# A change to a kernel

A Trainium2 kernel in raw Bass. Each change is traced through the code before it is run; then its result is given, and at the end why.

## The inputs

From the reference program:

~~~python
kernel_name = 'mk_conv_preact_d2_conv_nchw384_r4_29048f'
_drawn_inputs = setup_inputs
def setup_inputs(seed: int=0):
    np.random.seed(seed)
    _w = jnp.asarray
    def _rec_inputs():
        import jax
        import jax.numpy as jnp
        _gk = jax.random.key(seed)
        x = -0.0002221 + 1 * jax.random.normal(jax.random.fold_in(_gk, 1), (4, 96, 32, 32), jnp.float32)
        return x
    x = _rec_inputs()
    def _L0_conv_setup():
        import jax, jax.numpy as jnp
        import numpy as np
        NUM_HEADS = 8
        EPS = 1e-12
        def _l2norm(t):
            n = jnp.sqrt(jnp.sum(t * t, axis=-1, keepdims=True))
            return t / jnp.maximum(n, EPS)
        key = jax.random.key(seed)
        ks = jax.random.split(key, 4)
        c = 96
        x = jax.random.normal(ks[0], (4, c, 32, 32), dtype=jnp.float32)
        qkv_w = jax.random.normal(ks[1], (3 * c, c), dtype=jnp.float32) * (1.0 / np.sqrt(c))
        proj_w = jax.random.normal(ks[2], (c, c), dtype=jnp.float32) * (1.0 / np.sqrt(c))
        proj_b = jax.random.normal(ks[3], (c,), dtype=jnp.float32) * 0.01
        temperature = jnp.ones((NUM_HEADS, 1, 1), dtype=jnp.float32)
        return {'x': x, 'qkv_w': qkv_w, 'proj_w': proj_w, 'proj_b': proj_b, 'temperature': temperature}
    _L0_conv_all = _L0_conv_setup()
    _L0_conv_in = {k: v for k, v in _L0_conv_all.items() if k in ('qkv_w', 'proj_w', 'proj_b', 'temperature')}
    del _L0_conv_all
    def _L1_conv_setup():
        import jax, jax.numpy as jnp
        import numpy as np
        B, DIM, H, W = (2, 96, 64, 64)
        HID = DIM * 1
        P = 8
        key = jax.random.key(seed)
        k0, k1, k2, k3, k4 = jax.random.split(key, 5)
        x = jax.random.normal(k0, (B, DIM, H, W), jnp.float32)
        fft_filter = jax.random.normal(k1, (HID, P, P // 2 + 1), jnp.float32)
        w_in = jax.random.normal(k2, (HID, DIM), jnp.float32) * (1.0 / np.sqrt(DIM))
        w_dw = jax.random.normal(k3, (HID, 1, 3, 3), jnp.float32) * (1.0 / 3.0)
        w_out = jax.random.normal(k4, (DIM, HID // 2), jnp.float32) * (1.0 / np.sqrt(HID // 2))
        return {'x': x, 'fft_filter': fft_filter, 'w_in': w_in, 'w_dw': w_dw, 'w_out': w_out}
    _L1_conv_all = _L1_conv_setup()
    _L1_conv_in = {k: v for k, v in _L1_conv_all.items() if k in ('fft_filter', 'w_in', 'w_dw', 'w_out')}
    del _L1_conv_all
    return {'x': x, 'L0_conv_qkv_w': _L0_conv_in['qkv_w'], 'L0_conv_proj_w': _L0_conv_in['proj_w'], 'L0_conv_proj_b': _L0_conv_in['proj_b'], 'L0_conv_temperature': _L0_conv_in['temperature'], 'L1_conv_fft_filter': _L1_conv_in['fft_filter'], 'L1_conv_w_in': _L1_conv_in['w_in'], 'L1_conv_w_dw': _L1_conv_in['w_dw'], 'L1_conv_w_out': _L1_conv_in['w_out']}
def setup_inputs(seed=0):
    import zlib
    import numpy as np
    out = dict(_drawn_inputs(seed))
    spreads = {'L0_conv_temperature': (1.0, 0.6)}
    factors = {'L0_conv_proj_b': 6.22}
    for name, (base, spread) in spreads.items():
        noise = np.random.default_rng([zlib.crc32(name.encode()), seed]).standard_normal(out[name].shape)
        drawn = base * np.exp(spread * noise) if base else spread * noise
        out[name] = jnp.asarray(drawn.astype(out[name].dtype))
    for name, factor in factors.items():
        out[name] = (out[name] * factor).astype(out[name].dtype)
    return out
~~~

## The kernel

This version passes the check below. Lines that stand in the diff are not repeated here, as marked.

~~~python
import math
from contextlib import ExitStack
import numpy as np
import concourse.bass as bass
from concourse import mybir
ALU = mybir.AluOpType
ACT = mybir.ActivationFunctionType
AX = mybir.AxisListType
F32 = mybir.dt.float32
B, C, H, W = 4, 96, 32, 32
PIX = H * W
HEADS = 8
HD = C // HEADS
GROUP = C // 32
EPS = 1e-5
L2_EPS = 1e-12
P = 8
FREQ = P * P
HALF = PIX // 2
# ... lines 20 to 27 stand in the diff
def frequencies():
    own = [(0, 0), (0, 4), (4, 0), (4, 4)]
    pairs = [(ky, kx) for kx in (1, 2, 3) for ky in range(P)] + [(ky, kx) for kx in (0, 4) for ky in (1, 2, 3)]
    return own, pairs
def basis():
    own, pairs = frequencies()
    y, x = np.meshgrid(np.arange(P), np.arange(P), indexing="ij")
    waves, back = [], []
    for ky, kx in own:
        waves.append(np.cos(2 * math.pi * (ky * y + kx * x) / P))
        back.append(1 / FREQ)
    for ky, kx in pairs:
        for wave in (np.cos, np.sin):
            waves.append(wave(2 * math.pi * (ky * y + kx * x) / P))
            back.append(2 / FREQ)
    return np.stack([w.ravel() for w in waves], 1), np.array(back)
def both_patches(block):
    out = np.zeros((2 * FREQ, 2 * FREQ), np.float32)
    out[:FREQ, :FREQ] = block
    out[FREQ:, FREQ:] = block
    return out
def filter_selection():
    own, pairs = frequencies()
    keys = own + [k for k in pairs for _ in range(2)]
    out = np.zeros((P * (P // 2 + 1), 2 * FREQ), np.float32)
    for f, (ky, kx) in enumerate(keys):
        for row in {ky, (-ky) % P} if kx in (0, 4) else {ky}:
# ... lines 55 to 73 stand in the diff
    out[0, ::FREQ] = FREQ
    return out
def weave(chain, fill):
    out, done = [], 0
    for n, step in enumerate(chain):
        out.append(step)
        upto = (n + 1) * len(fill) // len(chain)
# ... lines 81 to 106 stand in the diff
    with ExitStack() as ctx:
        def sb(name, shape):
            return ctx.enter_context(nc.sbuf_tensor(name, shape, F32))
        def sem(name):
            return ctx.enter_context(nc.semaphore(name))
        X = sb("X", [C, B, PIX])
# ... lines 113 to 133 stand in the diff
        MEANW = sb("MEANW", [C, 1])
        POWER = sb("POWER", [C, 2])
        WARM = sb("WARM", [1, 2])
        BN = sb("BN", [C, B, 2, 6])
        MV = sb("MV", [C, B, 2])
        SG = sb("SG", [C, B, 2])
        ST = sb("ST", [C, B, 16])
        NEGVAR, VAR, RSTD, STD, SHIFT, MEANXN, BIAS, RQ, NMAX, SUM, RSUM, TT, NV2, V2E, R2 = (
            range(15))
        G = sb("G", [C, B, C])
        TK = sb("TK", [C, B, C])
        QQ = sb("QQ", [C, B, 2 * C])
        NRM = sb("NRM", [C, B, 2])
        RN = sb("RN", [C, B, 2])
        KL = sb("KL", [C, B, C])
        LM = sb("LM", [C, B, C])
        PR = sb("PR", [C, B, C])
        PJ = sb("PJ", [C, B, C])
        Q1 = sb("Q1", [C, B, C])
        A = sb("A", [C, B, C + 1])
        AT = sb("AT", [C, B, C])
        AGA = sb("AGA", [C, B, C])
        S2 = sb("S2", [C, B, 2])
        SG2 = sb("SG2", [C, B, 2])
        WI = sb("WI", [C, B, C])
        BT = sb("BT", [C + 1, B, C])
        def col(b, which):
            return ST[:, b, which:which + 1]
# ... lines 162 to 174 stand in the diff
        norm_set, rnorm_set, logit_set = sem("norm_set"), sem("rnorm_set"), sem("logit_set")
        kl_set, turned_sum = sem("kl_set"), sem("turned_sum")
        rq_set = sem("rq_set")
        exp_set, attn_set = sem("exp_set"), sem("attn_set")
        q1_sum, q1_set, m_sum, a_set = sem("q1_sum"), sem("q1_set"), sem("m_sum"), sem("a_set")
        ag_sum, aga_set, square_sum, s2_set = sem("ag_sum"), sem("aga_set"), sem("square_sum"), sem("s2_set")
        group2_sum, var2_set, rstd2_set, wi_set = sem("group2_sum"), sem("var2_set"), sem("rstd2_set"), sem("wi_set")
# ... lines 182 to 189 stand in the diff
        @block.sync
        def _(sp):
            sp.dma_start(X[:, 0, :], x[0]).then_inc(x_in[0], 16)
            sp.dma_start(CST[:, 0:K_EARLY], consts[:, 0:K_EARLY]).then_inc(early_in, 16)
# ... lines 194 to 211 stand in the diff
        @block.gpsimd
        def _(pool):
# ... lines 214 to 226 stand in the diff
                    pool.wait_ge(norm_set, b + 1)
                    nc.gpsimd.tensor_tensor(RN[:, b, :], NRM[:, b, :], POWER[:], ALU.pow).then_inc(rnorm_set, 1)
                elif step[0] == "group":
                    pool.wait_ge(var2_set, b + 1)
                    nc.gpsimd.tensor_tensor(col(b, R2), col(b, V2E), POWER[:, 0:1], ALU.pow).then_inc(rstd2_set, 1)
        @block.scalar
        def _(act):
            act.dma_start(WQK[:], wqkT).then_inc(weights_in, 16)
            act.dma_start(WV[:], wv).then_inc(weights_in, 16)
            act.dma_start(PRJ[:], projT).then_inc(weights_in, 16)
            act.dma_start(PB[:], proj_b).then_inc(weights_in, 16)
            act.dma_start(TEMP[:], temp).then_inc(weights_in, 16)
            act.dma_start(WIN[:], w_inT).then_inc(weights_in, 16)
            act.dma_start(CST[:, K_EARLY:K_ALL], consts[:, K_EARLY:K_ALL]).then_inc(late_in, 16)
            act.dma_start(FLT[:], filt).then_inc(late_in, 16)
            act.dma_start(DW[:], w_dw).then_inc(late_in, 16)
            act.dma_start(WOUT[:], w_outT).then_inc(late_in, 16)
            act.dma_start(XF[C:C + 1, :, :].rearrange("p b n -> p (b n)"), unit).then_inc(late_in, 16)
            act.wait_ge(pool_set, 1)
            nc.scalar.activation(WARM[:, 0:1], POWER[0:1, 0:1], ACT.Exp)
# ... lines 247 to 283 stand in the diff
            def then(ins):
                done[0] += 1
                ins.then_inc(v_done, 1)
                dve.wait_ge(v_done, done[0])
            v = nc.vector
            for step in ORDER:
                name, b = step[0], step[1]
                ps = CH[b % 2]
                if name == "stats":
                    dve.wait_ge(x_in[b], 16)
                    for h in range(2):
                        ins = v.bn_stats(BN[:, b, h, :], X[:, b, HALF * h:HALF * (h + 1)])
                        then(ins)
# ... lines 297 to 331 stand in the diff
                    v.tensor_tensor(QQ[:, b, :], WQK[:], ps[0:C, 0:2 * C], ALU.mult).then_inc(qk_set, 1)
                elif name == "logits":
                    dve.wait_ge(logit_sum, b + 1)
                    v.tensor_scalar(NRM[:, b, :], ps[0:C, 384:386], L2_EPS * L2_EPS, None,
                                    ALU.max).then_inc(norm_set, 1)
                    dve.wait_ge(rnorm_set, b + 1)
                    v.tensor_scalar(KL[:, b, :], ps[0:C, 192:192 + C], RN[:, b, 1:2], None,
                                    ALU.mult).then_inc(kl_set, 1)
                    v.tensor_tensor(col(b, RQ), RN[:, b, 0:1], TEMP[:], ALU.mult).then_inc(rq_set, 1)
                elif name == "softmax":
                    dve.wait_ge(turned_sum, b + 1)
                    dve.wait_ge(rq_set, b + 1)
                    then(v.scalar_tensor_tensor(LM[:, b, :], ps[0:C, 288:288 + C], col(b, RQ),
                                                CST[0:C, K_MASK:K_MASK + C], ALU.mult, ALU.add))
                    v.tensor_reduce(col(b, NMAX), LM[:, b, :], AX.X, ALU.max, negate=True).then_inc(logit_set, 1)
                elif name == "attend":
                    dve.wait_ge(exp_set, b + 1)
                    then(v.reciprocal(col(b, RSUM), col(b, SUM)))
                    v.tensor_scalar(PJ[:, b, :], PRJ[:], col(b, RSUM), None, ALU.mult).then_inc(attn_set, 1)
                    dve.wait_ge(q1_sum, b + 1)
# ... lines 352 to 357 stand in the diff
                                           ps[0:C, 96:96 + C], ALU.mult, ALU.add).then_inc(a_set, 1)
                elif name == "second":
                    dve.wait_ge(ag_sum, b + 1)
                    v.tensor_tensor(AGA[:, b, :], AT[:, b, :], ps[0:C, 288:288 + C], ALU.mult).then_inc(aga_set, 1)
                elif name == "square":
                    dve.wait_ge(square_sum, b + 1)
                    then(v.tensor_scalar(S2[:, b, 0:1], ps[0:C, 384:385], PB[:, 0:1], None, ALU.add))
                    then(v.tensor_tensor(col(b, TT), S2[:, b, 0:1], ps[0:C, 384:385], ALU.add))
                    v.scalar_tensor_tensor(S2[:, b, 1:2], col(b, TT), PB[:, 0:1], ps[0:C, 385:386],
                                           ALU.mult, ALU.add).then_inc(s2_set, 1)
                elif name == "group":
                    dve.wait_ge(group2_sum, b + 1)
                    then(v.tensor_copy(SG2[:, b, :], ps[0:C, 480:482]))
                    then(v.scalar_tensor_tensor(col(b, NV2), SG2[:, b, 0:1], SG2[:, b, 0:1], SG2[:, b, 1:2],
                                                ALU.mult, ALU.subtract))
                    v.tensor_scalar(col(b, V2E), col(b, NV2), -1.0, EPS, ALU.mult, ALU.add).then_inc(var2_set, 1)
                    v.tensor_scalar(A[:, b, C:C + 1], SG2[:, b, 0:1], -1.0, PB[:, 0:1],
                                    ALU.mult, ALU.add).then_inc(wi_set, 1)
                    dve.wait_ge(rstd2_set, b + 1)
                    v.tensor_scalar(WI[:, b, :], WIN[:], col(b, R2), None, ALU.mult).then_inc(wi_set, 1)
                elif name == "fold":
                    dve.wait_ge(bt_sum, b + 1)
                    v.tensor_copy(BT[:, b, :], ps[0:C + 1, 0:C]).then_inc(bt_set, 1)
                elif name == "filter":
                    h, n = step[2], through(V_STEPS, step)
# ... lines 383 to 403 stand in the diff
                return nc.tensor.matmul(o, lhsT, rhs, start=start, stop=stop)
            ident = CST[0:C, K_IDENT:K_IDENT + C]
            group = CST[0:C, K_GROUP:K_GROUP + C]
# ... lines 407 to 413 stand in the diff
                        pe.wait_ge(a_free, n - 2)
                    if name == "turn":
                        pe.wait_ge(xn_set, b + 1)
                        for s in range(STRIPS):
                            at = HALF * h + STRIP * s
                            ins = nc.tensor.transpose(bank[:, C * s:C * (s + 1)], XN[:, b, at:at + STRIP], ident)
                    elif name == "spec":
                        pe.wait_ge(a_free, through(A_STEPS, ("turn", b, h)))
                        if b == 0 and h == 0:
                            pe.wait_ge(late_in, 16 * 5)
# ... lines 424 to 451 stand in the diff
                        pe.wait_ge(weights_in, 16 * 6)
                        pe.wait_ge(pool_set, 3)
                    mm(ps[0:C, 0:2 * C], G[:, b, :], WQK[:]).then_inc(qk_sum, 1)
                elif name == "logits":
                    pe.wait_ge(qk_set, 2 * (b + 1))
                    mm(ps[0:C, 384:385], QQ[:, b, 0:C], ONES[:])
                    mm(ps[0:C, 385:386], QQ[:, b, C:2 * C], ONES[:])
                    mm(ps[0:C, 192:192 + C], TK[:, b, :], WQK[:, 0:C]).then_inc(logit_sum, 1)
                elif name == "softmax":
                    pe.wait_ge(kl_set, b + 1)
                    mm(ps[0:C, 288:288 + C], KL[:, b, :], ident).then_inc(turned_sum, 1)
                elif name == "attend":
                    pe.wait_ge(attn_set, b + 1)
                    mm(ps[0:C, 0:C], PR[:, b, :], PJ[:, b, :]).then_inc(q1_sum, 1)
                elif name == "mix":
                    pe.wait_ge(q1_set, b + 1)
                    mm(ps[0:C, 192:192 + C], WV[:], Q1[:, b, :])
                    mm(ps[0:C, 96:96 + C], Q1[:, b, :], WV[:]).then_inc(m_sum, 1)
                elif name == "second":
                    pe.wait_ge(a_set, 2 * (b + 1))
                    pe.wait_ge(mean_set, b + 1)
                    mm(ps[0:C, 384:385], AT[:, b, :], col(b, MEANXN))
                    mm(ps[0:C, 288:288 + C], G[:, b, :], AT[:, b, :]).then_inc(ag_sum, 1)
                elif name == "square":
                    pe.wait_ge(aga_set, b + 1)
                    mm(ps[0:C, 385:386], AGA[:, b, :], MEANW[:]).then_inc(square_sum, 1)
                elif name == "group":
                    pe.wait_ge(s2_set, b + 1)
                    mm(ps[0:C, 480:482], group, S2[:, b, :]).then_inc(group2_sum, 1)
                elif name == "fold":
                    pe.wait_ge(wi_set, 2 * (b + 1))
                    mm(ps[0:C + 1, 0:C], A[:, b, :], WI[:, b, :]).then_inc(bt_sum, 1)
                elif name == "filter":
                    h, n = step[2], through(V_STEPS, step)
                    pe.wait_ge(bt_set, b + 1)
                    pe.wait_ge(a_free, through(A_STEPS, ("spec", b, h)))
                    if n > 2:
                        pe.wait_ge(v_free, n - 2)
                    for s in range(STRIPS):
                        at = HALF * h + STRIP * s
# ... lines 492 to 535 stand in the diff
        "wqkT": qkv[:2 * C].T,
        "wv": qkv[2 * C:],
# ... lines 538 to 548 stand in the diff
    arrays = {f"in_{k}": np.ascontiguousarray(v) for k, v in arrays.items()}
    nc = bacc.Bacc("TRN2", target_bir_lowering=False, num_devices=1)
    args = [nc.dram_tensor(k, v.shape, mybir.dt.from_np(v.dtype), kind="ExternalInput").ap()
            for k, v in arrays.items()]
    out = nc.dram_tensor("out", [B, C, PIX], F32, kind="ExternalOutput").ap()
    build(nc, *args, out)
    r = run_bass_kernel_spmd(nc, [arrays], core_ids=[0])
    got = np.asarray(r.results[0]["out"])
    return got.reshape(B, C, 2, STRIPS, ROWS, P).transpose(0, 1, 2, 4, 3, 5).reshape(B, C, H, W)
~~~

## The check

Each version is built for the chip and then run in the instruction-level simulator with its race detector on. The run must end, and the outputs must be finite and agree with the reference within bounds. A version can fail by a data race, a semaphore race, a deadlock, NaN or inf, wrong values, a read of memory that it has not written, or a refusal by the build. The simulator fills memory that was never written with NaN and refuses most reads of bytes that still belong to an earlier tile.

## Change 1, to the kernel above

~~~diff
--- before.py
+++ after.py
@@ -20,8 +20,10 @@
 STRIP = 128
 STRIPS = HALF // STRIP
 GATED = C // 2
-BLK = 24
-NBLK = C // BLK
+GELU_AT = 64
+LANES = GELU_AT + GATED
+TAPS = 9
+PE_TAPS = (1, 1, 1, 1)
 PW = W + 2
 ROWS = H // 2
 MASKED = -1e30
@@ -55,19 +57,18 @@
             share = 0.5 if kx in (0, 4) and ky not in (0, 4) else 1.0
             out[row * (P // 2 + 1) + kx, f] = out[row * (P // 2 + 1) + kx, FREQ + f] = share
     return out
-K_IDENT, K_GROUP, K_MASK, K_DFT, K_BACK, K_SEL, K_EYE = 0, 96, 192, 288, 416, 544, 672
-K_EARLY = 192
-K_ALL = 704
+K_IDENT, K_GROUP, K_MASK, K_DFT, K_BACK, K_SEL = 0, 112, 208, 304, 432, 560
+K_EARLY = 208
+K_ALL = 688
 def constants():
     waves, back = basis()
     out = np.zeros((128, K_ALL), np.float32)
-    out[:C, K_IDENT:K_IDENT + C] = np.eye(C)
+    out[:LANES, K_IDENT:K_IDENT + LANES] = np.eye(LANES)
     out[:C, K_GROUP:K_GROUP + C] = np.kron(np.eye(C // GROUP), np.full((GROUP, GROUP), 1 / GROUP))
     out[:C, K_MASK:K_MASK + C] = MASKED * (1 - np.kron(np.eye(HEADS), np.ones((HD, HD))))
     out[:, K_DFT:K_DFT + 128] = both_patches(waves)
     out[:, K_BACK:K_BACK + 128] = both_patches((waves * back).T)
     out[:P * (P // 2 + 1), K_SEL:K_SEL + 128] = filter_selection()
-    out[:3 * BLK, K_EYE:K_EYE + BLK] = np.tile(np.eye(BLK), (3, 1))
     return out
 def unit_spectrum():
     out = np.zeros((1, B * PIX), np.float32)
@@ -81,26 +82,32 @@
         out += fill[done:upto]
         done = upto
     return out
+CHAIN = ("project", "logits", "softmax", "attend", "mix", "second", "square", "group", "fold")
 def make_order():
     def head(b):
-        return [("stats", b), ("norm", b), ("turn", b, 0), ("turn", b, 1), ("gram", b)]
-    def chain(b):
-        return [(s, b) for s in ("project", "logits", "softmax", "attend", "mix", "second", "square", "group", "fold")]
+        return [("turn", b, 0), ("turn", b, 1), ("gram", b)]
+    def chains(*images):
+        return [(s, b) for s in CHAIN for b in images]
     def spectrum(b):
         return [("spec", b, 0), ("spec", b, 1)]
     def front(b):
-        return [("filter", b, 0), ("filter", b, 1), ("back", b, 0), ("back", b, 1), ("shift", b)]
+        return [("filter", b, 0), ("filter", b, 1), ("back", b, 0), ("back", b, 1), ("conv", b)]
+    def taps(b):
+        return [("tap", b, t) for t in range(PE_TAPS[b], TAPS)]
     def rear(b):
-        return [("conv", b, 0), ("conv", b, 1), ("gate", b), ("final", b, 0), ("final", b, 1)]
-    order = head(0) + weave(chain(0), spectrum(0) + head(1) + spectrum(1))
-    order += weave(chain(1), front(0) + head(2) + spectrum(2))
-    order += weave(chain(2), front(1) + head(3) + spectrum(3) + rear(0))
-    order += weave(chain(3), front(2) + rear(1))
-    order += front(3)[:4] + rear(2) + front(3)[4:] + rear(3)
+        return [("gate", b), ("final", b, 0), ("final", b, 1)]
+    order = [("stats", 0), ("var", 0), ("norm", 0), ("stats", 1), ("var", 1), ("norm", 1)] + head(0)
+    order += [("stats", 2), ("var", 2), ("norm", 2)] + head(1) + [("setup", 0), ("stats", 3), ("var", 3), ("norm", 3)]
+    order += weave(chains(0, 1), spectrum(0) + head(2) + spectrum(1) + head(3) + spectrum(2))
+    order += weave(chains(2, 3), front(0) + taps(0)[:4] + front(1) + spectrum(3) + taps(0)[4:])
+    order += weave(taps(1), rear(0) + front(2))
+    order += weave(taps(2), rear(1) + front(3))
+    order += weave(taps(3), rear(2)) + rear(3)
     return order
 ORDER = make_order()
-A_STEPS = [s for s in ORDER if s[0] in ("turn", "spec", "back")]
-V_STEPS = [s for s in ORDER if s[0] in ("filter", "final")]
+A_STEPS = [s for s in ORDER if s[0] in ("turn", "spec", "back", "final")]
+V_STEPS = [s for s in ORDER if s[0] == "filter"]
+T_STEPS = [s for s in ORDER if s[0] == "tap"]
 def through(steps, step):
     return steps.index(step) + 1
 def build(nc, x, wqkT, wv, projT, proj_b, temp, filt, w_inT, w_outT, w_dw, consts, unit, out):
@@ -113,21 +120,21 @@
         XN = sb("XN", [C, B, PIX])
         XNT = sb("XNT", [STRIP, B, 2 * STRIPS, C])
         XF = sb("XF", [C + 1, B, PIX])
-        Z = sb("Z", [STRIP, B, 2 * STRIPS, C])
-        PAD = sb("PAD", [C, B, H + 2, PW])
-        SH = sb("SH", [3 * BLK, 2, NBLK, H, PW])
-        GE = sb("GE", [128, 2, HALF])
-        GT = sb("GT", [128, 2, HALF])
+        Z = sb("Z", [STRIP, B, 2 * STRIPS, LANES])
+        PAD = sb("PAD", [LANES, B, H + 2, PW])
+        ACC = sb("ACC", [LANES, B, PIX])
+        GE = sb("GE", [GATED, B, PIX])
+        GT = sb("GT", [GATED, B, PIX])
         CST = sb("CST", [128, K_ALL])
         WQK = sb("WQK", [C, 2 * C])
         WV = sb("WV", [C, C])
         PRJ = sb("PRJ", [C, C])
         WIN = sb("WIN", [C, C])
-        WOUT = sb("WOUT", [128, 2, C])
+        WOUT = sb("WOUT", [GATED, C])
         FLT = sb("FLT", [P * (P // 2 + 1), C])
         FREAL = sb("FREAL", [2 * FREQ, C])
-        DW = sb("DW", [3 * BLK, NBLK * 3])
-        DIAG = sb("DIAG", [3 * BLK, NBLK * 3, 32])
+        DW = sb("DW", [LANES, TAPS])
+        DIAG = sb("DIAG", [LANES, max(PE_TAPS), LANES])
         PB = sb("PB", [C, 1])
         TEMP = sb("TEMP", [C, 1])
         ONES = sb("ONES", [C, 1])
@@ -162,13 +169,14 @@
         CH = [ctx.enter_context(nc.psum_tensor(f"CH{i}", [128, 512], F32)) for i in range(2)]
         AB = [ctx.enter_context(nc.psum_tensor(f"AB{i}", [128, 512], F32)) for i in range(2)]
         VB = [ctx.enter_context(nc.psum_tensor(f"VB{i}", [128, 512], F32)) for i in range(2)]
-        CV = [ctx.enter_context(nc.psum_tensor(f"CV{i}", [128, 512], F32)) for i in range(2)]
+        CV = ctx.enter_context(nc.psum_tensor("CV", [128, 2, 512], F32))
         x_in = [sem(f"x_in{b}") for b in range(B)]
         early_in, weights_in, late_in = sem("early_in"), sem("weights_in"), sem("late_in")
         pool_set = sem("pool_set")
         diag_set, filter_sum, filter_set = sem("diag_set"), sem("filter_sum"), sem("filter_set")
         v_done = sem("v_done")
         stats_set, group_mean = sem("stats_set"), sem("group_mean")
+        shift_set, std_set, bias_set = sem("shift_set"), sem("std_set"), sem("bias_set")
         var_set, rstd_set, xn_set, mean_set = sem("var_set"), sem("rstd_set"), sem("xn_set"), sem("mean_set")
         gram_sum, gram_set = sem("gram_sum"), sem("gram_set")
         qk_sum, qk_set, logit_sum = sem("qk_sum"), sem("qk_set"), sem("logit_sum")
@@ -182,8 +190,7 @@
         bt_sum, bt_set = sem("bt_sum"), sem("bt_set")
         a_full, a_free = sem("a_full"), sem("a_free")
         v_full, v_free = sem("v_full"), sem("v_free")
-        shifted = [sem(f"shifted{b}") for b in range(B)]
-        conv_sum = [sem(f"conv_sum{i}") for i in range(2)]
+        conv_sum, tap_set = sem("conv_sum"), sem("tap_set")
         gelu_set, gate_set = sem("gelu_set"), sem("gate_set")
         stored = sem("stored")
         block = ctx.enter_context(nc.Block())
@@ -194,18 +201,9 @@
             for b in range(1, B):
                 sp.dma_start(X[:, b, :], x[b]).then_inc(x_in[b], 16)
             for step in ORDER:
-                if step[0] == "shift":
-                    b = step[1]
-                    sp.wait_ge(a_free, through(A_STEPS, ("back", b, 1)))
-                    if b >= 2:
-                        sp.wait_ge(conv_sum[1], b - 1)
-                    for dy in range(3):
-                        for k in range(NBLK):
-                            sp.dma_start(SH[BLK * dy:BLK * (dy + 1), b % 2, k, :, :],
-                                         PAD[BLK * k:BLK * (k + 1), b, dy:dy + H, :]).then_inc(shifted[b], 16)
-                elif step[0] == "final":
+                if step[0] == "final":
                     _, b, h = step
-                    sp.wait_ge(v_free, through(V_STEPS, step))
+                    sp.wait_ge(a_free, through(A_STEPS, step))
                     sp.dma_start(out[b][:, HALF * h:HALF * (h + 1)],
                                  X[:, b, HALF * h:HALF * (h + 1)]).then_inc(stored, 16)
             sp.wait_ge(stored, 16 * 2 * B)
@@ -214,13 +212,15 @@
             nc.gpsimd.memset(POWER[:], -0.5).then_inc(pool_set, 1)
             nc.gpsimd.memset(ONES[:], 1.0).then_inc(pool_set, 1)
             nc.gpsimd.memset(MEANW[:], 1.0 / PIX).then_inc(pool_set, 1)
+            nc.gpsimd.memset(Z[:, :, :, GATED:GELU_AT].rearrange("p b s z -> p (b s) z"),
+                             0.0).then_inc(pool_set, 1)
             nc.gpsimd.memset(PAD[:, :, 0::H + 1, :], 0.0).then_inc(pool_set, 1)
             nc.gpsimd.memset(PAD[:, :, 1:H + 1, 0::PW - 1], 0.0).then_inc(pool_set, 1)
             pool.wait_ge(pool_set, 2)
             nc.gpsimd.tensor_tensor(WARM[:, 1:2], ONES[0:1, 0:1], POWER[0:1, 0:1], ALU.pow)
             for step in ORDER:
                 b = step[1]
-                if step[0] == "norm":
+                if step[0] == "var":
                     pool.wait_ge(var_set, b + 1)
                     nc.gpsimd.tensor_tensor(col(b, RSTD), col(b, VAR), POWER[:, 0:1], ALU.pow).then_inc(rstd_set, 1)
                 elif step[0] == "logits":
@@ -247,37 +247,37 @@
             n = 0
             for step in ORDER:
                 b = step[1]
-                if step[0] in ("turn", "spec", "back"):
+                if step[0] in ("turn", "spec", "back", "final"):
                     h = step[2]
                     bank = AB[n % 2]
                     n += 1
                     act.wait_ge(a_full, n)
+                    bias, func = 0.0, ACT.Copy
                     if step[0] == "turn":
                         dst = XNT[:, b, STRIPS * h:STRIPS * (h + 1), :]
                         src = bank[:, 0:STRIPS * C].rearrange("p (s c) -> p s c", c=C)
                     elif step[0] == "spec":
                         dst, src = XF[0:C, b, HALF * h:HALF * (h + 1)], bank[0:C, :]
+                    elif step[0] == "back":
+                        if b == 0 and h == 0:
+                            act.wait_ge(pool_set, 6)
+                        dst = PAD[:, b, 1 + ROWS * h:1 + ROWS * (h + 1), 1:1 + W]
+                        src = bank[0:LANES, :].rearrange("c (y x) -> c y x", x=W)
                     else:
-                        if n <= len(A_STEPS) and b == 0 and h == 0:
-                            act.wait_ge(pool_set, 5)
-                        dst = PAD[:, b, 1 + ROWS * h:1 + ROWS * (h + 1), 1:1 + W].rearrange(
-                            "c y (s x) -> c s y x", x=P)
-                        src = bank[0:C, :].rearrange("c (s y x) -> c s y x", s=STRIPS, x=P)
-                    if step[0] == "back":
-                        for s in range(STRIPS):
-                            ins = nc.scalar.activation(dst[:, s], src[:, s], ACT.Copy)
-                        ins.then_inc(a_free, 1)
-                    else:
-                        nc.scalar.activation(dst, src, ACT.Copy).then_inc(a_free, 1)
+                        dst, src = X[:, b, HALF * h:HALF * (h + 1)], bank[0:C, :]
+                        bias, func = col(b, BIAS), ACT.Identity
+                    nc.scalar.activation(dst, src, func, bias=bias).then_inc(a_free, 1)
+                elif step[0] == "norm":
+                    act.wait_ge(shift_set, b + 1)
+                    nc.scalar.activation(XN[:, b, :], X[:, b, :], ACT.Identity, bias=col(b, SHIFT),
+                                         scale=col(b, RSTD)).then_inc(xn_set, 1)
                 elif step[0] == "softmax":
                     act.wait_ge(logit_set, b + 1)
                     nc.scalar.activation(PR[:, b, :], LM[:, b, :], ACT.Exp, bias=col(b, NMAX),
                                          accum_out=col(b, SUM)).then_inc(exp_set, 1)
                 elif step[0] == "gate":
-                    act.wait_ge(conv_sum[0], b + 1)
-                    if b >= 2:
-                        act.wait_ge(gate_set, b - 1)
-                    nc.scalar.activation(GE[:, b % 2, :], CV[0][:, :], ACT.Gelu).then_inc(gelu_set, 1)
+                    act.wait_ge(tap_set, through(T_STEPS, ("tap", b, TAPS - 1)))
+                    nc.scalar.activation(GE[:, b, :], ACC[GELU_AT:LANES, b, :], ACT.Gelu).then_inc(gelu_set, 1)
         @block.vector
         def _(dve):
             done = [0]
@@ -297,35 +297,33 @@
                     then(v.bn_aggr(MV[:, b, :], BN[:, b, :, :].rearrange("p h s -> p (h s)")))
                     v.scalar_tensor_tensor(MV[:, b, 1:2], MV[:, b, 0:1], MV[:, b, 0:1], MV[:, b, 1:2],
                                            ALU.mult, ALU.add).then_inc(stats_set, 1)
-                elif name == "norm":
+                elif name == "var":
                     dve.wait_ge(group_mean, b + 1)
-                    then(v.tensor_copy(SG[:, b, :], ps[0:C, 480:482]))
+                    then(v.tensor_copy(SG[:, b, :], CV[0:C, 1, 2 * b:2 * b + 2]))
                     then(v.scalar_tensor_tensor(col(b, NEGVAR), SG[:, b, 0:1], SG[:, b, 0:1], SG[:, b, 1:2],
                                                 ALU.mult, ALU.subtract))
                     v.tensor_scalar(col(b, VAR), col(b, NEGVAR), -1.0, EPS, ALU.mult, ALU.add).then_inc(var_set, 1)
-                    if b == 0:
-                        dve.wait_ge(weights_in, 16 * 6)
-                    v.tensor_tensor(col(b, BIAS), SG[:, b, 0:1], PB[:], ALU.add)
+                elif name == "norm":
                     dve.wait_ge(rstd_set, b + 1)
-                    v.tensor_tensor(col(b, STD), col(b, VAR), col(b, RSTD), ALU.mult)
-                    then(v.scalar_tensor_tensor(col(b, SHIFT), SG[:, b, 0:1], -1.0, col(b, RSTD),
-                                                ALU.mult, ALU.mult))
-                    v.tensor_scalar(XN[:, b, :], X[:, b, :], col(b, RSTD), col(b, SHIFT),
-                                    ALU.mult, ALU.add).then_inc(xn_set, 1)
+                    v.scalar_tensor_tensor(col(b, SHIFT), SG[:, b, 0:1], -1.0, col(b, RSTD),
+                                           ALU.mult, ALU.mult).then_inc(shift_set, 1)
+                    dve.wait_ge(shift_set, b + 1)
                     v.tensor_scalar(col(b, MEANXN), MV[:, b, 0:1], col(b, RSTD), col(b, SHIFT),
                                     ALU.mult, ALU.add).then_inc(mean_set, 1)
+                    v.tensor_tensor(col(b, STD), col(b, VAR), col(b, RSTD), ALU.mult).then_inc(std_set, 1)
+                elif name == "setup":
+                    dve.wait_ge(filter_sum, 1)
+                    v.tensor_copy(FREAL[:], CV[:, 0, 0:C]).then_inc(filter_set, 1)
+                    dve.wait_ge(late_in, 16 * 5)
+                    for t in range(max(PE_TAPS)):
+                        v.tensor_scalar(DIAG[:, t, :], CST[0:LANES, K_IDENT:K_IDENT + LANES], DW[:, t:t + 1],
+                                        None, ALU.mult).then_inc(diag_set, 1)
                 elif name == "gram":
                     dve.wait_ge(gram_sum, b + 1)
                     v.tensor_copy(G[:, b, :], ps[0:C, 0:C]).then_inc(gram_set, 1)
                     if b == 0:
-                        dve.wait_ge(filter_sum, 1)
-                        v.tensor_copy(FREAL[:], CV[0][:, 0:C]).then_inc(filter_set, 1)
-                        dve.wait_ge(late_in, 16 * 5)
-                        v.tensor_tensor(DIAG[:],
-                                        CST[0:3 * BLK, K_EYE:K_EYE + 32].unsqueeze(1).broadcast_to(
-                                            [3 * BLK, NBLK * 3, 32]),
-                                        DW[:].unsqueeze(2).broadcast_to([3 * BLK, NBLK * 3, 32]),
-                                        ALU.mult).then_inc(diag_set, 1)
+                        dve.wait_ge(weights_in, 16 * 6)
+                    v.tensor_tensor(col(b, BIAS), SG[:, b, 0:1], PB[:], ALU.add).then_inc(bias_set, 1)
                 elif name == "project":
                     dve.wait_ge(qk_sum, b + 1)
                     v.tensor_copy(TK[:, b, :], ps[0:C, C:2 * C]).then_inc(qk_set, 1)
@@ -352,6 +350,7 @@
                     v.tensor_copy(Q1[:, b, :], ps[0:C, 0:C]).then_inc(q1_set, 1)
                 elif name == "mix":
                     dve.wait_ge(m_sum, b + 1)
+                    dve.wait_ge(std_set, b + 1)
                     v.scalar_tensor_tensor(AT[:, b, :], CST[0:C, K_IDENT:K_IDENT + C], col(b, STD),
                                            ps[0:C, 192:192 + C], ALU.mult, ALU.add).then_inc(a_set, 1)
                     v.scalar_tensor_tensor(A[:, b, 0:C], CST[0:C, K_IDENT:K_IDENT + C], col(b, STD),
@@ -383,21 +382,30 @@
                     dve.wait_ge(v_full, n)
                     if b == 0 and h == 0:
                         dve.wait_ge(filter_set, 1)
-                    v.tensor_tensor(Z[:, b, STRIPS * h:STRIPS * (h + 1), :],
-                                    VB[(n - 1) % 2][:, 0:STRIPS * C].rearrange("p (s c) -> p s c", c=C),
-                                    FREAL[:].unsqueeze(1).broadcast_to([2 * FREQ, STRIPS, C]),
-                                    ALU.mult).then_inc(v_free, 1)
+                    zs = Z[:, b, STRIPS * h:STRIPS * (h + 1), :]
+                    for first, at in ((0, 0), (GATED, GELU_AT)):
+                        ins = v.tensor_tensor(
+                            zs[:, :, at:at + GATED],
+                            VB[(n - 1) % 2][:, 0:STRIPS * C].rearrange("p (s c) -> p s c", c=C)[
+                                :, :, first:first + GATED],
+                            FREAL[:, first:first + GATED].unsqueeze(1).broadcast_to([2 * FREQ, STRIPS, GATED]),
+                            ALU.mult)
+                    ins.then_inc(v_free, 1)
+                elif name == "tap":
+                    t, n = step[2], through(T_STEPS, step)
+                    first = t == PE_TAPS[b]
+                    if first:
+                        dve.wait_ge(conv_sum, b + 1)
+                    else:
+                        dve.wait_ge(tap_set, through(T_STEPS, ("tap", b, t - 1)))
+                    acc = ACC[:, b, :].rearrange("c (y x) -> c y x", x=W)
+                    before = CV[0:LANES, :, :].rearrange("c h (y x) -> c (h y) x", x=W) if first else acc
+                    dy, dx = divmod(t, 3)
+                    v.scalar_tensor_tensor(acc, PAD[:, b, dy:dy + H, dx:dx + W], DW[:, t:t + 1], before,
+                                           ALU.mult, ALU.add).then_inc(tap_set, 1)
                 elif name == "gate":
                     dve.wait_ge(gelu_set, b + 1)
-                    dve.wait_ge(conv_sum[1], b + 1)
-                    if b >= 2:
-                        dve.wait_ge(v_full, through(V_STEPS, ("final", b - 2, 1)))
-                    v.tensor_tensor(GT[:, b % 2, :], GE[:, b % 2, :], CV[1][:, :], ALU.mult).then_inc(gate_set, 1)
-                elif name == "final":
-                    h, n = step[2], through(V_STEPS, step)
-                    dve.wait_ge(v_full, n)
-                    v.tensor_scalar(X[:, b, HALF * h:HALF * (h + 1)], VB[(n - 1) % 2][0:C, :],
-                                    col(b, BIAS), None, ALU.add).then_inc(v_free, 1)
+                    v.tensor_tensor(GT[:, b, :], GE[:, b, :], ACC[0:GATED, b, :], ALU.mult).then_inc(gate_set, 1)
         @block.tensor
         def _(pe):
             def mm(o, lhsT, rhs, start=True, stop=True):
@@ -407,7 +415,7 @@
             for step in ORDER:
                 name, b = step[0], step[1]
                 ps = CH[b % 2]
-                if name in ("turn", "spec", "back"):
+                if name in ("turn", "spec", "back", "final"):
                     h, n = step[2], through(A_STEPS, step)
                     bank = AB[(n - 1) % 2]
                     if n > 2:
@@ -424,28 +432,38 @@
                         for s in range(STRIPS):
                             ins = mm(bank[0:C, STRIP * s:STRIP * (s + 1)], XNT[:, b, STRIPS * h + s, :],
                                      CST[:, K_DFT:K_DFT + 128])
+                    elif name == "back":
+                        pe.wait_ge(v_free, through(V_STEPS, ("filter", b, h)))
+                        if b == 0 and h == 0:
+                            pe.wait_ge(pool_set, 4)
+                        rows = bank[0:LANES, :].rearrange("c (y s x) -> c s y x", s=STRIPS, x=P)
+                        for s in range(STRIPS):
+                            ins = mm(rows[:, s], Z[:, b, STRIPS * h + s, :], CST[:, K_BACK:K_BACK + 128])
                     else:
-                        pe.wait_ge(v_free, through(V_STEPS, ("filter", b, h)))
-                        for s in range(STRIPS):
-                            ins = mm(bank[0:C, STRIP * s:STRIP * (s + 1)], Z[:, b, STRIPS * h + s, :],
-                                     CST[:, K_BACK:K_BACK + 128])
+                        if b == 0 and h == 0:
+                            pe.wait_ge(bias_set, B)
+                        mm(bank[0:C, :], AT[:, b, :], XN[:, b, HALF * h:HALF * (h + 1)], stop=False)
+                        pe.wait_ge(gate_set, b + 1)
+                        ins = mm(bank[0:C, :], WOUT[:],
+                                 GT[:, b, :].rearrange("p (h y s x) -> p h s y x", h=2, y=ROWS, x=P)[:, h],
+                                 start=False)
                     ins.then_inc(a_full, 1)
                 elif name == "stats":
                     pe.wait_ge(stats_set, b + 1)
                     if b == 0:
                         pe.wait_ge(early_in, 16)
+                    mm(CV[0:C, 1, 2 * b:2 * b + 2], group, MV[:, b, :]).then_inc(group_mean, 1)
+                elif name == "gram":
+                    pe.wait_ge(a_free, through(A_STEPS, ("turn", b, 1)))
                     if b >= 2:
                         pe.wait_ge(bt_set, b - 1)
-                    mm(ps[0:C, 480:482], group, MV[:, b, :]).then_inc(group_mean, 1)
-                elif name == "gram":
-                    pe.wait_ge(a_free, through(A_STEPS, ("turn", b, 1)))
                     for s in range(2 * STRIPS):
                         ins = mm(ps[0:C, 0:C], XNT[:, b, s, :], XNT[:, b, s, :], start=(s == 0),
                                  stop=(s == 2 * STRIPS - 1))
                     ins.then_inc(gram_sum, 1)
-                    if b == 0:
-                        pe.wait_ge(late_in, 16 * 5)
-                        mm(CV[0][:, 0:C], CST[0:P * (P // 2 + 1), K_SEL:K_SEL + 128], FLT[:]).then_inc(filter_sum, 1)
+                elif name == "setup":
+                    pe.wait_ge(late_in, 16 * 5)
+                    mm(CV[:, 0, 0:C], CST[0:P * (P // 2 + 1), K_SEL:K_SEL + 128], FLT[:]).then_inc(filter_sum, 1)
                 elif name == "project":
                     pe.wait_ge(gram_set, b + 1)
                     if b == 0:
@@ -492,44 +510,30 @@
                         ins = mm(VB[(n - 1) % 2][:, C * s:C * (s + 1)], XF[:, b, at:at + STRIP], BT[:, b, :])
                     ins.then_inc(v_full, 1)
                 elif name == "conv":
-                    gate = step[2]
-                    if gate == 0:
-                        pe.wait_ge(shifted[b], 16 * 3 * NBLK)
-                        if b == 0:
-                            pe.wait_ge(diag_set, 1)
-                            pe.wait_ge(filter_set, 1)
-                        else:
-                            pe.wait_ge(gelu_set, b)
-                    elif b:
-                        pe.wait_ge(gate_set, b)
-                    for dx in range(3):
-                        for q in range(4):
-                            k, h = 2 * gate + q % 2, q // 2
-                            ins = mm(CV[gate][32 * q:32 * (q + 1), :], DIAG[:, 3 * k + dx, :],
-                                     SH[:, b % 2, k, ROWS * h:ROWS * (h + 1), dx:dx + W],
-                                     start=(dx == 0), stop=(dx == 2))
-                    ins.then_inc(conv_sum[gate], 1)
-                elif name == "final":
-                    h, n = step[2], through(V_STEPS, step)
-                    if n > 2:
-                        pe.wait_ge(v_free, n - 2)
-                    if b == 0 and h == 0:
-                        pe.wait_ge(late_in, 16 * 5)
-                    bank = VB[(n - 1) % 2]
-                    mm(bank[0:C, :], AT[:, b, :], XN[:, b, HALF * h:HALF * (h + 1)], stop=False)
-                    pe.wait_ge(gate_set, b + 1)
-                    mm(bank[0:C, :], WOUT[:, h, :],
-                       GT[:, b % 2, :].rearrange("p (y s x) -> p s y x", y=ROWS, x=P),
-                       start=False).then_inc(v_full, 1)
+                    pe.wait_ge(a_free, through(A_STEPS, ("back", b, 1)))
+                    if b == 0:
+                        pe.wait_ge(filter_set, 1)
+                        pe.wait_ge(var_set, B)
+                        pe.wait_ge(diag_set, max(PE_TAPS))
+                    else:
+                        pe.wait_ge(tap_set, through(T_STEPS, ("tap", b - 1, PE_TAPS[b - 1])))
+                    for h in range(2):
+                        for t in range(PE_TAPS[b]):
+                            dy, dx = divmod(t, 3)
+                            ins = mm(CV[0:LANES, h, :], DIAG[:, t, :],
+                                     PAD[:, b, ROWS * h + dy:ROWS * (h + 1) + dy, dx:dx + W],
+                                     start=(t == 0), stop=(t == PE_TAPS[b] - 1))
+                    ins.then_inc(conv_sum, 1)
 def kernel(**inputs):
     import concourse.bacc as bacc
     from concourse.bass_utils import run_bass_kernel_spmd
     f32 = np.float32
     qkv = np.asarray(inputs["L0_conv_qkv_w"])
     w_out = np.asarray(inputs["L1_conv_w_out"])
-    w_outT = np.zeros((2, 2, 32, 2, C), f32)
-    for h in range(2):
-        w_outT[h, :, :BLK, h, :] = w_out.T.reshape(2, BLK, C)
+    gates_first = np.r_[GATED:C, 0:GATED]
+    dw = np.zeros((LANES, TAPS), f32)
+    dw[:GATED] = np.asarray(inputs["L1_conv_w_dw"]).reshape(C, TAPS)[GATED:]
+    dw[GELU_AT:] = np.asarray(inputs["L1_conv_w_dw"]).reshape(C, TAPS)[:GATED]
     x = np.asarray(inputs["x"]).reshape(B, C, 2, ROWS, STRIPS, P).transpose(0, 1, 2, 4, 3, 5)
     arrays = {
         "x": x.reshape(B, C, PIX),
@@ -538,11 +542,10 @@
         "projT": np.asarray(inputs["L0_conv_proj_w"]).T,
         "proj_b": np.asarray(inputs["L0_conv_proj_b"]).reshape(C, 1),
         "temp": np.repeat(np.asarray(inputs["L0_conv_temperature"]).reshape(HEADS), HD).reshape(C, 1),
-        "filt": np.asarray(inputs["L1_conv_fft_filter"]).reshape(C, P * (P // 2 + 1)).T,
-        "w_inT": np.asarray(inputs["L1_conv_w_in"]).T,
-        "w_outT": w_outT.reshape(128, 2, C),
-        "w_dw": np.asarray(inputs["L1_conv_w_dw"]).reshape(NBLK, BLK, 3, 3).transpose(2, 1, 0, 3).reshape(
-            3 * BLK, NBLK * 3),
+        "filt": np.asarray(inputs["L1_conv_fft_filter"]).reshape(C, P * (P // 2 + 1)).T[:, gates_first],
+        "w_inT": np.asarray(inputs["L1_conv_w_in"]).T[:, gates_first],
+        "w_outT": w_out.T,
+        "w_dw": dw,
         "consts": constants(),
         "unit": unit_spectrum(),
     }
~~~

### Trace

1. Inventory of the diff, in order.
   - Constants: GELU_AT=64, LANES=64+48=112, TAPS=9, PE_TAPS all 1. CST is relaid: IDENT 0, GROUP 112, MASK 208, DFT 304, BACK 432, SEL 560, K_EARLY 208, K_ALL 688.
   - `make_order`: chains run in image pairs, there are new steps "var", "setup" and "tap", "final" moves to A_STEPS, and T_STEPS is new.
   - Buffers: Z, PAD, GE, GT, WOUT, DW and DIAG are reshaped, ACC is new, and SH is gone. CV becomes one PSUM tensor [128,2,512].
   - Semaphores: shift_set, std_set, bias_set and tap_set are new, conv_sum is single, and `shifted` is gone.
   - Sync: the shift DMAs are removed, and final waits on a_free.
   - Pool: one more memset, and RSTD moves to "var".
   - Scalar: norm, final and back are redone, and gate reads ACC.
   - Vector: var/norm/setup/gram are split, filter writes two halves, and taps are new.
   - Tensor: stats goes into CV bank 1, the `bt_set` wait now stands in gram, and back, final, setup and conv are redone.
   - Host: weights are permuted by gates_first.

2. Constants. IDENT takes columns 0..111, GROUP 112..207, MASK 208..303, DFT 304..431, BACK 432..559, SEL 560..687. The early DMA carries 0..207, which covers `group` and all of the identity. MASK is late, and DVE waits `late_in, 16 * 5` in setup, before any softmax. The five late DMAs are CST, FLT, DW, WOUT and XF.

3. Space. X, XN, XF, ACC, GE and GT take 6 x 16384 = 98304 bytes per partition. XNT is 12288, Z 14336, PAD 18496 and CST 2752, together 146176. Some fourteen [C,B,C] arrays of 1536 bytes, QQ at 3072 and small items bring it to roughly 172 KB, well below 208 KiB. PSUM has CH 2 + AB 2 + VB 2 + CV 2 = 8 banks.

4. Early statistics. Could PE write CV bank 1 for image 1 while DVE reads image 0's columns? PE waits `stats_set, b + 1`. DVE issues that increment after `then(v.tensor_copy(SG[:, b, :], CV[0:C, 1, 2 * b:2 * b + 2]))` of image 0 has completed. The accesses are ordered. The filter matmul is in CV bank 0, a different bank.

5. Norm. DVE waits `rstd_set`, writes SHIFT with `shift_set`, then waits it before reading. ScalarE waits `shift_set, b + 1`, and RSTD from Pool is ordered through DVE's wait. ACTIVATE accepts per-partition scale and bias pointers, as the Trainium skill's page "ScalarE: Activation LUTs" states. X's arrival is covered through x_in, stats and shift.

6. The order, by hand. The prefix is stats/var/norm 0, stats/var/norm 1, head(0), stats/var/norm 2, head(1), setup, stats/var/norm 3. Next comes `weave(chains(0, 1), spectrum(0) + head(2) + spectrum(1) + head(3) + spectrum(2))`.
   - The chain has 9 x 2 = 18 entries: project 0, project 1, logits 0, logits 1, softmax 0, softmax 1, attend 0, attend 1, mix 0, ..., group 1, fold 0, fold 1. Fold 0 is entry 17 of 18.
   - The fill has 2+3+2+3+2 = 12 entries: spec(0,0), spec(0,1), turn(2,0), turn(2,1), gram(2), and so on. Gram(2) is the fifth.
   - `upto = (n + 1) * len(fill) // len(chain)`. Entry 1 gives 0, entry 2 gives 1, entry 3 gives 2, entry 5 gives 3, entry 6 gives 4, entry 7 gives 84//18 = 4, entry 8 gives 96//18 = 5, entry 18 gives 12.
   - Gram(2) therefore follows attend 1, ahead of mix 0 and ahead of fold 0.

7. What does PE wait for in gram(2)? First `pe.wait_ge(a_free, through(A_STEPS, ("turn", b, 1)))`. A_STEPS up to there are turn 0 twice, turn 1 twice, spec 0 twice and turn 2 twice, so the value is 8. ScalarE reaches it, since xn_set for image 2 was produced in the prefix.
   Then, with `if b >= 2:`, comes `pe.wait_ge(bt_set, b - 1)`, which is bt_set >= 1 for b=2.

8. Who increments bt_set? The only line is in DVE's fold: `v.tensor_copy(BT[:, b, :], ps[0:C + 1, 0:C]).then_inc(bt_set, 1)`. It follows `dve.wait_ge(bt_sum, b + 1)`. The bt_sum increment comes from PE's fold: `mm(ps[0:C + 1, 0:C], A[:, b, :], WI[:, b, :]).then_inc(bt_sum, 1)`. PE walks ORDER in one stream, and fold 0 stands after gram(2) there. PE cannot reach the matmul that would release its own wait.
   DVE meanwhile passes attend 1, because q1_sum 2 came from PE's attend 1. It then stops at gram(2) on gram_sum >= 3, which PE never posts. ScalarE stops at the next spec, on a_full.

9. Could bt_set reach 1 by another route? The conv, filter and back hunks add no bt_set increment, and filter on PE only waits on it. No branch skips the wait for b=2. The old order placed head(2) in the weave after chain(0), so fold 0 came first there. The paired chains remove that property, while the wait protects CH0, which image 0's chain still uses.

10. Does anything earlier stop the build?
   - The back matmul writes `rows[:, s]`, 16 runs of 8 = 128 elements inside one AB bank, for 128 moving columns.
   - ACC[64:112] spans 48 partitions from 64 into GE at partition 0.
   - GT's view has dims s, y, x for N = 4 x 16 x 8 = 512.
   - The Z memset on Pool is in SBUF. Pool_set runs 1..6, and the waits at 4 and 6 match Z and PAD.

   No operand among these breaks a stated rule.

11. Later places, briefly.
   - Conv 0 waits filter_set, `var_set, B` and `diag_set, 1`, so the CV readers are finished. Conv b>0 waits the previous image's first tap, its only CV reader.
   - Taps chain through tap_set before each reuse of ACC.
   - Channel order agrees: w_in, filt and dw all put the second half first, GELU is taken on rows 64..111 (original channels 0..47), and w_out.T is [48,96].
   - BIAS reaches ScalarE through `bias_set, B`, PE and a_full.

   None of these is reached before the stall.

12. Weighing. One fault was found, and it holds on every schedule: PE waits at gram(2) for bt_set >= 1, which depends on PE's own later fold 0. Steps 4 and 5 show no unordered access before that point. The forecast is that the kernel hangs with PE, DVE and ScalarE all blocked, during the first woven section.

Verdict before the run: it deadlocks (chance of passing: 3 in 100).

### Result

The version deadlocked.

~~~text
DeadlockException: Deadlock detected!
simulate(): machine quiescent with 54 timeline(s) still parked — deadlock:
  core 0 I-152: parked on SemWait { wait: SyncWait { sync_type: semaphore, id: 148, ant_name: Some("a_full"), wait_mode: sem_ge_imm, wait_value: Some(9), wait_reg: None }, receive_overhead_ns: 8 }
  core 0 I-340: parked on SemWait { wait: SyncWait { sync_type: semaphore, id: 121, ant_name: Some("gram_sum"), wait_mode: sem_ge_imm, wait_value: Some(3), wait_reg: None }, receive_overhead_ns: 7 }
[cut]
~~~

## Trying a fix

Steps 6 to 8 found this fault. DVE parks on `gram_sum` at 3 and ScalarE on `a_full` at 9, since PE's gram(2) wants `bt_set` at 1 ahead of fold 0; gram(3) has the same slip with fold 1. Both grams must follow the folds.

~~~diff
--- before.py
+++ after.py
@@ -99,5 +99,6 @@
     order = [("stats", 0), ("var", 0), ("norm", 0), ("stats", 1), ("var", 1), ("norm", 1)] + head(0)
     order += [("stats", 2), ("var", 2), ("norm", 2)] + head(1) + [("setup", 0), ("stats", 3), ("var", 3), ("norm", 3)]
-    order += weave(chains(0, 1), spectrum(0) + head(2) + spectrum(1) + head(3) + spectrum(2))
+    order += weave(chains(0, 1), spectrum(0) + head(2)[:2] + spectrum(1) + head(3)[:2] + spectrum(2))
+    order += head(2)[2:] + head(3)[2:]
     order += weave(chains(2, 3), front(0) + taps(0)[:4] + front(1) + spectrum(3) + taps(0)[4:])
     order += weave(taps(1), rear(0) + front(2))
~~~

Gram(2) and gram(3) now stand after folds 0 and 1, so PE has issued the fold matmuls that `bt_set` at 1 and 2 depends on before it waits for them, and the wait still protects CH0 and CH1. The turns and spectra keep their relative order, so the `a_full` and `a_free` counts agree. All four grams precede final(0, 0), which needs `bias_set` at 4. What remains includes the conv, tap and gate code; its waits read as ordered and its channel order agrees. Chance of passing: 85 in 100.

The patched version passed the check.

The run confirms that gram(2) and gram(3) after both folds clear the stall, and that the conv, tap and gate code passes; the patched version was not run on a chip. The patch cures the fault. Gram(3) had to follow fold 1 in any case, because of its wait for `bt_set` at 2. Gram(2) needed only fold 0, so its place behind fold 1 is stricter than its wait asks; it could also stand directly after fold 0.

## Why change 1 failed

The deciding rule comes from the code: one in-order engine stream cannot pass a wait whose increment depends on its own later instruction. Before the change the `bt_set` wait stood in stats, and head(2) was woven into chain(1), after all of chain(0). A chip would hang too, since unsatisfiable semaphore waits are listed as a hang cause in the Trainium skill's "Debugging Trainium Hangs".

The trace in hindsight. The forecast was right, by the true cause, and steps 6 to 8 decided it. Step 3 miscounts: "Some fourteen [C,B,C] arrays of 1536 bytes"; the printed lines show twelve (G, TK, KL, LM, PR, PJ, Q1, A, AT, AGA, WI, BT), and A is 1552 bytes. The space conclusion stands. The operands of step 10 got past the build; the later waits of step 11 were not reached in the failing version, and they held in the patched version.

To carry over. When a shared step order is interleaved anew, place each cross-image wait in its engine's stream and confirm that the increment it needs does not depend on a later step of that same stream.
